# Sharing the low-half subtraction of the softmax weights between VectorE and GpSimd, with a separate completion semaphore for each half of a head

A Trainium2 kernel in raw Bass, reviewed for correctness before it was run.

## The reference

~~~python
import numpy as np
import jax
import jax.numpy as jnp
def _softmax(x, axis=-1):
    return jax.nn.softmax(x, axis=axis)
def _gelu(x):
    return jax.nn.gelu(x, approximate=True)
def _silu(x):
    return jax.nn.silu(x)
def _sigmoid(x):
    return jax.nn.sigmoid(x)
def _layernorm(x, axis=-1, eps=1e-05):
    m = jnp.mean(x, axis=axis, keepdims=True)
    v = jnp.var(x, axis=axis, keepdims=True)
    return (x - m) / jnp.sqrt(v + eps)
def _scatter_add(tgt, idx, src, axis=0):
    return tgt.at[idx].add(src)
def _segment_sum(src, seg, n):
    return jax.ops.segment_sum(src, seg, n)
kernel_name = 'mk_perceiver_d1_seqx_r2_7561ce'
def setup_inputs(seed: int=0):
    np.random.seed(seed)
    _w = jnp.asarray
    def _rec_inputs():
        import jax
        import jax.numpy as jnp
        _rk = jax.random.key(seed)
        x = -0.0002928 + 1 * jax.random.normal(jax.random.fold_in(_rk, 1), (2, 128, 512), jnp.float32)
        _lenS = 128 - jax.random.randint(jax.random.fold_in(_rk, 7), (2,), 0, max(1, 128 // 4) + 1, jnp.int32)
        _lenS2 = 2048 - jax.random.randint(jax.random.fold_in(_rk, 8), (2,), 0, max(1, 2048 // 4) + 1, jnp.int32)
        _ctx_1024P = jax.random.normal(jax.random.fold_in(_rk, 11), (2, 16, 512), jnp.float32)
        _ctx_1024c = jax.random.dirichlet(jax.random.fold_in(_rk, 511), 0.3 * jnp.ones((16,), jnp.float32), (2, 2048))
        _ctx_1024t = jnp.einsum('bsk,bkd->bsd', _ctx_1024c, _ctx_1024P)
        _ctx_1024t = _ctx_1024t * jax.lax.rsqrt(jnp.mean(jnp.square(_ctx_1024t)) + 1e-12) * 0.953939
        ctx_1024 = -1.39393e-06 + 0.999914 * (_ctx_1024t + 0.3 * jax.random.normal(jax.random.fold_in(_rk, 611), (2, 2048, 512), jnp.float32))
        return (x, ctx_1024)
    x, ctx_1024 = _rec_inputs()
    def _L0_xattn_setup():
        import jax, jax.numpy as jnp
        import numpy as np
        D_MODEL = 512
        N_HEAD = 16
        D_HEAD = D_MODEL // N_HEAD
        B, Q, K = (2, 1024, 1024)
        key = jax.random.key(seed)
        ks = jax.random.split(key, 11)
        s = 1.0 / np.sqrt(D_MODEL)
        return {'q': jax.random.normal(ks[0], (B, Q, D_MODEL), jnp.float32), 'k': jax.random.normal(ks[1], (B, K, D_MODEL), jnp.float32), 'v': jax.random.normal(ks[2], (B, K, D_MODEL), jnp.float32), 'Wq': jax.random.normal(ks[3], (D_MODEL, D_MODEL), jnp.float32) * s, 'bq': jnp.zeros((D_MODEL,), jnp.float32), 'Wk': jax.random.normal(ks[4], (D_MODEL, D_MODEL), jnp.float32) * s, 'bk': jnp.zeros((D_MODEL,), jnp.float32), 'Wv': jax.random.normal(ks[5], (D_MODEL, D_MODEL), jnp.float32) * s, 'bv': jnp.zeros((D_MODEL,), jnp.float32), 'Wo': jax.random.normal(ks[6], (D_MODEL, D_MODEL), jnp.float32) * s, 'bo': jnp.zeros((D_MODEL,), jnp.float32)}
    _L0_xattn_all = _L0_xattn_setup()
    _L0_xattn_in = {k: v for k, v in _L0_xattn_all.items() if k in ('Wq', 'bq', 'Wk', 'bk', 'Wv', 'bv', 'Wo', 'bo')}
    del _L0_xattn_all
    def _L0_attn_setup():
        import jax, jax.numpy as jnp
        import numpy as np
        DIMS = 512
        HEADS = 16
        HEAD_DIM = DIMS // HEADS
        key = jax.random.key(seed)
        k_x, k_q, k_k, k_v = jax.random.split(key, 4)
        scale = 1.0 / np.sqrt(DIMS)
        return {'input_seq_embs': jax.random.normal(k_x, (4, 2048, DIMS), dtype=jnp.float32), 'W_Q': jax.random.normal(k_q, (DIMS, DIMS), dtype=jnp.float32) * scale, 'W_K': jax.random.normal(k_k, (DIMS, DIMS), dtype=jnp.float32) * scale, 'W_V': jax.random.normal(k_v, (DIMS, DIMS), dtype=jnp.float32) * scale}
    _L0_attn_all = _L0_attn_setup()
    _L0_attn_in = {k: v for k, v in _L0_attn_all.items() if k in ('W_Q', 'W_K', 'W_V')}
    del _L0_attn_all
    def _L0_ffn_setup():
        import jax, jax.numpy as jnp
        import numpy as np
        DIM = 512
        def _reference_tuple_inner(x, W_r, W_k, W_v, mu_r, mu_k):
            B, T, C = x.shape
            x_prev = jnp.concatenate([jnp.zeros((B, 1, C), x.dtype), x[:, :-1, :]], axis=1)
            xr = mu_r * x + (1.0 - mu_r) * x_prev
            xk = mu_k * x + (1.0 - mu_k) * x_prev
            r = jax.nn.sigmoid(jnp.einsum('btc,dc->btd', xr, W_r))
            k = jnp.einsum('btc,dc->btd', xk, W_k)
            k_act = jnp.square(jax.nn.relu(k))
            out = r * jnp.einsum('btc,dc->btd', k_act, W_v)
            new_state = x[:, -1, :]
            return (out, new_state)
        key = jax.random.key(seed)
        ks = jax.random.split(key, 6)
        B, T, C = (8, 1024, DIM)
        x = jax.random.normal(ks[0], (B, T, C), dtype=jnp.float32)
        s = 1.0 / np.sqrt(C)
        W_r = jax.random.uniform(ks[1], (C, C), jnp.float32, -s, s)
        W_k = jax.random.uniform(ks[2], (C, C), jnp.float32, -s, s)
        W_v = jax.random.uniform(ks[3], (C, C), jnp.float32, -s, s)
        mu_r = jax.random.uniform(ks[4], (C,), jnp.float32)
        mu_k = jax.random.uniform(ks[5], (C,), jnp.float32)
        return {'x': x, 'W_r': W_r, 'W_k': W_k, 'W_v': W_v, 'mu_r': mu_r, 'mu_k': mu_k}
    _L0_ffn_all = _L0_ffn_setup()
    _L0_ffn_in = {k: v for k, v in _L0_ffn_all.items() if k in ('W_r', 'W_k', 'W_v', 'mu_r', 'mu_k')}
    del _L0_ffn_all
    return {'x': x, 'ctx_1024': ctx_1024, 'L0_xattn_Wq': _L0_xattn_in['Wq'], 'L0_xattn_bq': _L0_xattn_in['bq'], 'L0_xattn_Wk': _L0_xattn_in['Wk'], 'L0_xattn_bk': _L0_xattn_in['bk'], 'L0_xattn_Wv': _L0_xattn_in['Wv'], 'L0_xattn_bv': _L0_xattn_in['bv'], 'L0_xattn_Wo': _L0_xattn_in['Wo'], 'L0_xattn_bo': _L0_xattn_in['bo'], 'L0_attn_W_Q': _L0_attn_in['W_Q'], 'L0_attn_W_K': _L0_attn_in['W_K'], 'L0_attn_W_V': _L0_attn_in['W_V'], 'L0_ffn_W_r': _L0_ffn_in['W_r'], 'L0_ffn_W_k': _L0_ffn_in['W_k'], 'L0_ffn_W_v': _L0_ffn_in['W_v'], 'L0_ffn_mu_r': _L0_ffn_in['mu_r'], 'L0_ffn_mu_k': _L0_ffn_in['mu_k']}
def reference(x, ctx_1024, L0_xattn_Wq, L0_xattn_bq, L0_xattn_Wk, L0_xattn_bk, L0_xattn_Wv, L0_xattn_bv, L0_xattn_Wo, L0_xattn_bo, L0_attn_W_Q, L0_attn_W_K, L0_attn_W_V, L0_ffn_W_r, L0_ffn_W_k, L0_ffn_W_v, L0_ffn_mu_r, L0_ffn_mu_k):
    import jax
    import jax.numpy as jnp
    def _L0_xattn_ref(q, k, v, Wq, bq, Wk, bk, Wv, bv, Wo, bo):
        import jax, jax.numpy as jnp
        import numpy as np
        D_MODEL = 512
        N_HEAD = 16
        D_HEAD = D_MODEL // N_HEAD
        B, Q, K = (2, 1024, 1024)
        Bq, Qlen, D = q.shape
        Klen = k.shape[1]
        qh = (q @ Wq + bq).reshape(Bq, Qlen, N_HEAD, D_HEAD).transpose(0, 2, 1, 3)
        kh = (k @ Wk + bk).reshape(Bq, Klen, N_HEAD, D_HEAD).transpose(0, 2, 1, 3)
        vh = (v @ Wv + bv).reshape(Bq, Klen, N_HEAD, D_HEAD).transpose(0, 2, 1, 3)
        logits = jnp.einsum('bhqd,bhkd->bhqk', qh, kh) / np.sqrt(D_HEAD).astype(np.float32)
        attn = jax.nn.softmax(logits, axis=-1)
        out = jnp.einsum('bhqk,bhkd->bhqd', attn, vh)
        out = out.transpose(0, 2, 1, 3).reshape(Bq, Qlen, D)
        return out @ Wo + bo
    def _L0_attn_ref(input_seq_embs, W_Q, W_K, W_V):
        import jax, jax.numpy as jnp
        import numpy as np
        DIMS = 512
        HEADS = 16
        HEAD_DIM = DIMS // HEADS
        B, L, d = input_seq_embs.shape
        H, hd = (HEADS, HEAD_DIM)
        Q = (input_seq_embs @ W_Q.T).reshape(B, L, H, hd)
        K = (input_seq_embs @ W_K.T).reshape(B, L, H, hd)
        V = (input_seq_embs @ W_V.T).reshape(B, L, H, hd)
        sK = jax.nn.softmax(jnp.swapaxes(K, -1, -2), axis=-1)
        tran_V = jnp.einsum('bldh,blhe->blde', sK, V)
        out = jnp.einsum('blhd,blde->blhe', jax.nn.softmax(Q, axis=-1), tran_V)
        return out.reshape(B, L, d)
    def _L0_ffn_ref(x, W_r, W_k, W_v, mu_r, mu_k):
        import jax, jax.numpy as jnp
        import numpy as np
        DIM = 512
        def _reference_tuple_inner(x, W_r, W_k, W_v, mu_r, mu_k):
            B, T, C = x.shape
            x_prev = jnp.concatenate([jnp.zeros((B, 1, C), x.dtype), x[:, :-1, :]], axis=1)
            xr = mu_r * x + (1.0 - mu_r) * x_prev
            xk = mu_k * x + (1.0 - mu_k) * x_prev
            r = jax.nn.sigmoid(jnp.einsum('btc,dc->btd', xr, W_r))
            k = jnp.einsum('btc,dc->btd', xk, W_k)
            k_act = jnp.square(jax.nn.relu(k))
            out = r * jnp.einsum('btc,dc->btd', k_act, W_v)
            new_state = x[:, -1, :]
            return (out, new_state)
        return _reference_tuple_inner(x, W_r, W_k, W_v, mu_r, mu_k)[0]
    x = x + _L0_xattn_ref(_layernorm(x, axis=-1), ctx_1024, ctx_1024, L0_xattn_Wq, L0_xattn_bq, L0_xattn_Wk, L0_xattn_bk, L0_xattn_Wv, L0_xattn_bv, L0_xattn_Wo, L0_xattn_bo)
    x = x + _L0_attn_ref(_layernorm(x, axis=-1), L0_attn_W_Q, L0_attn_W_K, L0_attn_W_V)
    x = x + _L0_ffn_ref(_layernorm(x, axis=-1), L0_ffn_W_r, L0_ffn_W_k, L0_ffn_W_v, L0_ffn_mu_r, L0_ffn_mu_k)
    return x
_drawn_inputs = setup_inputs
def setup_inputs(seed=0):
    import zlib
    import numpy as np
    out = dict(_drawn_inputs(seed))
    spreads = {'L0_xattn_bq': (0.0, 0.403),
     'L0_xattn_bk': (0.0, 0.8),
     'L0_xattn_bv': (0.0, 0.1),
     'L0_xattn_bo': (0.0, 0.1)}
    factors = {'L0_ffn_W_r': 3.149, 'L0_ffn_mu_r': 7.721}
    for name, (base, spread) in spreads.items():
        noise = np.random.default_rng([zlib.crc32(name.encode()), seed]).standard_normal(out[name].shape)
        drawn = base * np.exp(spread * noise) if base else spread * noise
        out[name] = jnp.asarray(drawn.astype(out[name].dtype))
    for name, factor in factors.items():
        out[name] = (out[name] * factor).astype(out[name].dtype)
    return out
~~~

## The kernel before

This version passed the check below.

Parts that the change does not touch are left out, as marked.

~~~python
from contextlib import ExitStack
import concourse.bass as bass
from concourse import mybir
F32 = mybir.dt.float32
F32R = mybir.dt.float32r
BF16 = mybir.dt.bfloat16
F16 = mybir.dt.float16
ALU = mybir.AluOpType
ACT = mybir.ActivationFunctionType
AX_X = mybir.AxisListType.X
P = 128
B = 2
LQ = 128
D = 512
KT = D // P
LK = 2048
H = 16
HD = D // H
MT = D // P
HPT = P // HD
CH = 512
NCH = LK // CH
TT = CH // P
NKT = LK // P
UNITS = MT + TT
UB = 2
NSLOT = 4
VC = 3 * HD + 1
SR = 3 * HD
HALF = NKT // 2
FH = HALF * LQ
TG = P // H
NG = LQ // TG
EPS = 1e-5
SCALE = 1.0 / HD ** 0.5
LIFT = 14 * 0.6931471805599453 / SCALE
def perceiver(nc, x, ctx_t, wq, wk, wv, wo, w_q, w_k, w_v, f_r, f_k, f_v, cols, rows, ident, mask, out):
    v_dram = nc.dram_tensor("v_rows", [B, LQ, D], F32, kind="Internal").ap()
    wk_lo_dram = nc.dram_tensor("wk_lo_kept", [P, KT * D], F32, kind="Internal").ap()
    o_dram = nc.dram_tensor("mixed_rows", [B, LQ, D], F32, kind="Internal").ap()
    with ExitStack() as ctx:
        def sem(name):
            return ctx.enter_context(nc.semaphore(name))
        base = (nc.sbuf_base + 31) // 32 * 32
        at = [base]
        def place(name, shape, dt, size=None):
            n = 1
            for s in shape[1:]:
                n *= s
            n *= 2 if dt in (BF16, F16) else 4
            t = nc.alloc_sbuf_tensor_at(name, shape, dt, offset=at[0])
            at[0] += (n + 31) // 32 * 32
# ... lines 53 to 71 left out
        k_stack = place("k_stack", [P, 3, LK], F32R)
        p_full = place("p_full", [P, 2, FH], F32)
        p_hi = place("p_hi", [P, 3, FH], F16)
        p_lo = place("p_lo", [P, 3, FH], F16)
        assert at[0] <= both_end
        at[0] = wk_lo_at
# ... lines 78 to 134 left out
        relu = place("relu", [P, MT, B, LQ], F32)
        ka = place("ka", [P, MT, B, LQ], F32)
        assert at[0] <= v_at + 16384
        at[0] = both_end
        gate = place("gate", [P, B, D], F32)
        fin = place("fin", [P, B, D], F32)
        at[0] = base + 7 * 8192
        a_tt = place("a_tt", [P, B, KT, LQ], F32)
        v_sb = place("v_sb", [P, B, D], F32)
        assert at[0] <= v_at
        at[0] = both_end + 8192
        sq = place("sq", [P, B, D], F32)
        sk = place("sk", [P, B, D], F32)
        at[0] = both_end + 8192 + 8192 + 512
        mx = place("mx", [P, B, 48], F32)
        sm = place("sm", [P, B, 48], F32)
        rs = place("rs", [P, B, 48], F32)
        ps = ctx.enter_context(nc.psum_tensor("ps", [P, 8, 512], F32))
        in_x, in_wq, in_wk, in_wv = sem("in_x"), sem("in_wq"), sem("in_wk"), sem("in_wv")
        in_small = sem("in_small")
        in_chunk = sem("in_chunk")
        q_stacked = sem("q_stacked")
        k_stacked = [sem(f"k_stacked{i}") for i in range(NSLOT)]
        wk_lo_kept = sem("wk_lo_kept")
        wk_lo_back = sem("wk_lo_back")
        eps_set = sem("eps_set")
        const_set = sem("const_set")
        ones_set = sem("ones_set")
        zeros_set = sem("zeros_set")
        exp_loaded = sem("exp_loaded")
        w_hi_set, w_lo_set = sem("w_hi_set"), sem("w_lo_set")
        ln_stat, ln_std, ln_out, ln_t, ln_tc = sem("ln_stat"), sem("ln_std"), sem("ln_out"), sem("ln_t"), sem("ln_tc")
        q_mm, q_out = sem("q_mm"), sem("q_out")
        q_hi_set, q_lo_set = sem("q_hi_set"), sem("q_lo_set")
        c_hi_set, c_lo_set = sem("c_hi_set"), sem("c_lo_set")
        unit_mm = sem("unit_mm")
        unit_hi = sem("unit_hi")
        unit_lo = sem("unit_lo")
        v_mid, v_low = sem("v_mid"), sem("v_low")
        s_mm, s_max = sem("s_mm"), sem("s_max")
        m_red, m_hi, m_lo, m_mm, m_row = sem("m_red"), sem("m_hi"), sem("m_lo"), sem("m_mm"), sem("m_row")
        st_mm, p_exp, p_low, pv_mm = sem("st_mm"), sem("p_exp"), sem("p_low"), sem("pv_mm")
        a_out, dve_chain = sem("a_out"), sem("dve_chain")
        def k_slot(h):
            return k_stack[:, h % NSLOT, :] if h % NSLOT < 3 else k_stack3[:, :]
        def unit_no(b, c, u):
            return (b * NCH + c) * UNITS + u
        def v_units(n):
            return n // UNITS * TT + max(n % UNITS - MT, 0)
        T = {n: sem("t_" + n) for n in (
            "in_w0 in_w1 in_w2 in_w3 in_w4 in_w5 in_w6 in_x in_rows in_mask xo a a_tr a_tc y x1 std ln xn tr tc qkv mx sub "
            "exp v_sb v_st v_ld soft qt_mm q_tc k_tc g_mm g_m o_mm og o_st o_ld x2 std2 xn2 tr2 zero xp prev mix_k mix_r k_mm r_mm "
            "relu ka gate f_mm f_mul fin out chain pool om").split()}
        block = ctx.enter_context(nc.Block())
        NU = B * NCH * UNITS
        @block.sync
        def _(sp):
            def load_chunk(n):
                if n:
                    sp.wait_ge(c_hi_set, n)
                    sp.wait_ge(c_lo_set, n)
                if n == NCH:
                    sp.wait_ge(st_mm, 2 * (H - NSLOT + 1))
                sp.dma_start(c_raw[:, :, :], ctx_t[n]).then_inc(in_chunk, 16)
            sp.dma_start(w_raw[:, 0, :, :], wk).then_inc(in_wk, 16)
            load_chunk(0)
            sp.dma_start(w_raw[:, 1, :, :], wv).then_inc(in_wv, 16)
            sp.dma_start(x_in[:, :, :], x.rearrange("(b p) d -> p b d", p=P)).then_inc(in_x, 16)
            sp.dma_start(colt[:, :, :], cols).then_inc(in_small, 16)
            sp.dma_start(id32[:, :], ident).then_inc(in_small, 16)
            sp.dma_start(wq_sb[:, :, :], wq).then_inc(in_wq, 16)
            for b in range(B):
                load_chunk(b * NCH + (b == 0))
                if b == 0:
                    sp.wait_ge(w_lo_set, 1)
                    sp.dma_start(wk_lo_dram, wk_lo[:, :, :].rearrange("p k n -> p (k n)").bitcast(F32)).then_inc(wk_lo_kept, 16)
                else:
                    sp.wait_ge(st_mm, 2 * H * b)
                    sp.wait_ge(wk_lo_kept, 16)
                    sp.dma_start(wk_lo[:, :, :].rearrange("p k n -> p (k n)").bitcast(F32), wk_lo_dram).then_inc(wk_lo_back, 16)
                    load_chunk(b * NCH + 1)
                sp.wait_ge(q_hi_set, b + 1)
                sp.wait_ge(q_lo_set, b + 1)
# ... lines 218 to 229 left out
                for h in range(H):
# ... lines 231 to 233 left out
                    if h >= NSLOT:
                        sp.wait_ge(st_mm, 2 * (g - NSLOT + 1))
                    for r, part in enumerate((k_hi, k_lo, k_hi)):
                        sp.dma_start(k_slot(h)[HD * r:HD * r + HD, :].bitcast(F32),
                                     part[HD * j:HD * j + HD, m, :].bitcast(F32)).then_inc(k_stacked[h % NSLOT], 16)
                if b == B - 1:
                    sp.wait_ge(st_mm, 2 * B * H)
                    sp.dma_start(x_res[:, :, :], x.rearrange("(b p) d -> p b d", p=P)).then_inc(T["in_x"], 16)
                    sp.dma_start(bias_rows[:, :, :], rows).then_inc(T["in_rows"], 16)
# ... lines 243 to 263 left out
        def _(pe):
# ... lines 265 to 279 left out
            def project(b, c, u):
# ... lines 281 to 283 left out
                for i, (wh, xh) in enumerate(((0, 0), (0, 1), (1, 0))):
# ... lines 285 to 288 left out
                    if n == 0 or n == MT:
                        pe.wait_ge(w_lo_set if wh else w_hi_set, 1 + (n == MT))
                    if b and c == 0 and u == 0 and wh:
                        pe.wait_ge(wk_lo_back, 16)
                    for kt in range(KT):
                        if u >= MT:
                            tt = u - MT
                            lhs = (c_lo if xh else c_hi)[:, s, kt, tt * P:tt * P + P]
                            rhs = (wv_lo if wh else wv_hi)[:, kt, :]
                        else:
                            lhs = (wk_lo if wh else wk_hi)[:, kt, u * P:u * P + P]
                            rhs = (c_lo if xh else c_hi)[:, s, kt, :]
                        last = pe.matmul(ps[:, UB + n % 4, :], lhs, rhs, start=i == 0 and kt == 0, stop=i == 2 and kt == KT - 1)
                last.then_inc(unit_mm, 1)
            def scores(b, h, pair):
                g = b * H + h
                if pair == 0:
                    pe.wait_ge(k_stacked[h % NSLOT], 48 * (g // NSLOT + 1))
                    if h < NSLOT:
                        pe.wait_ge(ones_set, NSLOT * b + h + 1)
                    if h == 0:
                        pe.wait_ge(zeros_set, b + 1)
                for i in (2 * pair, 2 * pair + 1):
                    s = 4 * g + i
                    if s >= 2:
                        pe.wait_ge(s_max, s - 1)
                    pe.matmul(ps[:, s % 2, :], q_stack[:, h, :], k_slot(h)[:, i * CH:(i + 1) * CH],
                              start=True, stop=True).then_inc(s_mm, 1)
            def max_row(b, h):
                g = b * H + h
                pe.wait_ge(m_lo, g + 1)
                if g:
                    pe.wait_ge(m_row, g)
                pe.matmul(ps[:, 7, 0:P], m_cols[:, g % 2, :], id_r[:, :], start=True, stop=True).then_inc(m_mm, 1)
            def scores_t(b, h, i):
                g = b * H + h
                x_ = 2 * g + i
                if i == 0:
                    pe.wait_ge(m_row, g + 1)
                if x_ >= 2:
                    pe.wait_ge(p_exp, 2 * (x_ - 1))
                for k in range(HALF):
                    kt = i * HALF + k
                    last = pe.matmul(ps[:, 2 + 2 * (x_ % 2) + k // 4, (k % 4) * LQ:(k % 4) * LQ + LQ],
                                     k_slot(h)[:, kt * P:kt * P + P], q_stack[:, h, :], start=True, stop=True)
                last.then_inc(st_mm, 1)
            def weighted(b, h, i):
                g = b * H + h
                x_ = 2 * g + i
                if g % HPT == 0 and i == 0 and g:
                    pe.wait_ge(a_out, g // HPT)
                col = (h % HPT) * VC
                pe.wait_ge(p_low, x_ + 1)
                for k in range(HALF):
                    kt = i * HALF + k
                    pe.matmul(ps[:, 6, col:col + VC], p_hi[:, x_ % 3, k * LQ:k * LQ + LQ],
                              v_parts[:, kt, h, :], start=kt == 0, stop=False)
                    last = pe.matmul(ps[:, 6, col + HD:col + VC], p_lo[:, x_ % 3, k * LQ:k * LQ + LQ],
                                     v_parts[:, kt, h, HD:VC], start=False, stop=kt == NKT - 1)
                last.then_inc(pv_mm, 1)
            for b in range(B):
                for c in range(NCH):
                    for u in range(UNITS):
                        project(b, c, u)
                        if b == 0 and c == 0 and u == MT - 1:
                            x_transposed()
                        if b == 0 and c == 0 and u == MT + 1:
                            project_q()
                        if c == NCH - 1 and u >= MT + 1:
                            if u == MT + 1:
                                pe.wait_ge(q_stacked, 16 * 12 * (b + 1))
                            if u < UNITS - 1:
                                scores(b, 0, u - MT - 1)
                max_row(b, 0)
                scores(b, 1, 0)
                pe.wait_ge(unit_lo, (b + 1) * NCH * UNITS)
                scores_t(b, 0, 0)
                scores(b, 1, 1)
                scores(b, 2, 0)
                scores_t(b, 0, 1)
                max_row(b, 1)
                scores(b, 2, 1)
                max_row(b, 2)
                pe.wait_ge(v_low, (b + 1) * NCH * TT)
                pe.wait_ge(const_set, 1)
                for h in range(1, H):
                    for i in range(2):
                        scores_t(b, h, i)
                        if h + 2 < H:
                            scores(b, h + 2, i)
                        weighted(b, h - 1, i)
                    if h + 2 < H:
                        max_row(b, h + 2)
                for i in range(2):
# ... lines 383 to 454 left out
            pe.wait_ge(T["ka"], MT)
            for t in range(B):
                gemm(ps[:, t, :], lambda kt: ka[:, kt, t, :], lambda kt: f_v_sb[:, kt, :]).then_inc(T["f_mm"], 1)
        @block.scalar
        def _(act):
            def chunk_hi(n):
                act.wait_ge(in_chunk, 16 * (n + 1))
                if n % NCH >= 2:
                    act.wait_ge(unit_mm, (n - 1) * UNITS)
                elif n >= NCH:
                    act.wait_ge(st_mm, 2 * (n // NCH * H - NSLOT + 2 + n % NCH))
                act.activation(c_hi[:, n % 2, :, :], c_raw[:, :, :], ACT.Copy).then_inc(c_hi_set, 1)
            def x_std():
                act.wait_ge(eps_set, 1)
                for t in range(B):
                    act.wait_ge(ln_stat, t + 1)
                    act.activation(std[:, t:t + 1], mv[:, t, 1:2], ACT.Sqrt, bias=eps[:, :]).then_inc(ln_std, 1)
            def x_transposed():
                for t in range(B):
                    act.wait_ge(ln_t, t + 1)
                    act.activation(xn0_t[:, :, t, :], ps[:, 6 + t, :].rearrange("p (k q) -> p k q", k=KT), ACT.Copy).then_inc(ln_tc, 1)
            def project_q():
                for m in range(MT):
                    act.wait_ge(q_mm, m + 1)
                    act.activation(qa[:, :, m * P:m * P + P],
                                   ps[:, (0, 1, 6, 7)[m], 0:B * LQ].rearrange("p (b q) -> p b q", b=B),
                                   ACT.Identity, bias=colt[:, 0, m:m + 1]).then_inc(q_out, 1)
                act.wait_ge(q_out, MT)
            def q_high(b):
                if b:
                    act.wait_ge(pv_mm, 2 * H * b)
                act.activation(q_hi[:, :], qa[:, b, :], ACT.Copy).then_inc(q_hi_set, 1)
            def v_middle(n):
                v = v_units(n)
                act.wait_ge(unit_lo, n + 1)
                act.activation(v_parts[:, v % NKT, :, 2 * HD:3 * HD],
                               r1[:, v % 2, :].rearrange("p (h e) -> p h e", h=H), ACT.Copy).then_inc(v_mid, 1)
            def exps(g, i):
                x_ = 2 * g + i
                act.wait_ge(st_mm, x_ + 1)
                src = ps[:, 2 + 2 * (x_ % 2):4 + 2 * (x_ % 2), :].rearrange("p b c -> p (b c)")
                if x_ >= 2:
                    act.wait_ge(p_low, x_ - 1)
                act.activation(p_full[:, x_ % 2, :], src, ACT.Exp, scale=SCALE).then_inc(p_exp, 1)
                if x_ >= 3:
                    act.wait_ge(pv_mm, x_ - 2)
                act.activation(p_hi[:, x_ % 3, :], src, ACT.Exp, scale=SCALE).then_inc(p_exp, 1)
            def max_row(b, h):
                g = b * H + h
                act.wait_ge(m_mm, g + 1)
                act.activation(q_stack[SR:P, h, :], ps[SR:P, 7, 0:LQ], ACT.Copy).then_inc(m_row, 1)
            act.wait_ge(in_wk, 16)
            act.activation(wk_hi[:, :, :], w_raw[:, 0, :, :], ACT.Copy).then_inc(w_hi_set, 1)
            chunk_hi(0)
            act.wait_ge(in_wv, 16)
            act.activation(wv_hi[:, :, :], w_raw[:, 1, :, :], ACT.Copy).then_inc(w_hi_set, 1)
            x_std()
            act.wait_ge(in_small, 32)
            for b in range(B):
                if b:
                    chunk_hi(b * NCH)
                    q_high(b)
                for c in range(NCH):
                    for u in range(UNITS):
                        n = unit_no(b, c, u)
                        if c == NCH - 1 and u == MT:
                            if b:
                                act.wait_ge(exp_loaded, b)
                            act.activation(warm[:, :], eps[:, :], ACT.Exp).then_inc(exp_loaded, 1)
                        act.wait_ge(unit_mm, n + 1)
                        if u >= MT:
                            if n == MT:
                                act.wait_ge(w_lo_set, 2)
                            act.activation(v_parts[:, c * TT + u - MT, :, HD:2 * HD],
                                           ps[:, UB + n % 4, :].rearrange("p (h e) -> p h e", h=H), ACT.Copy).then_inc(unit_hi, 1)
                            if u > MT:
                                v_middle(n - 1)
                            if u == UNITS - 1:
                                v_middle(n)
                        else:
                            act.activation(k_hi[:, u, c * CH:(c + 1) * CH], ps[:, UB + n % 4, :], ACT.Identity,
                                           bias=colt[:, 1, u:u + 1]).then_inc(unit_hi, 1)
                        if b == 0 and c == 0 and u == MT - 1:
                            x_transposed()
# ... lines 539 to 562 left out
                act.wait_ge(T["qkv"], 3 * t + 1)
                act.activation(v_sb[:, t, :], ps[:, 4 + 3 * t, :], ACT.Copy).then_inc(T["v_sb"], 1)
                for i, s_ in enumerate((sk, sq)):
                    act.wait_ge(T["sub"], 2 * t + i + 1)
                    act.activation(s_[:, t, :], s_[:, t, :], ACT.Exp).then_inc(T["exp"], 1)
            for t in range(B):
                for i in range(4):
                    act.wait_ge(T["qt_mm"], 8 * t + 2 * i + 1)
                    act.activation(q_t[:, t, :, 4 * i:4 * i + 4].rearrange("p q h -> p h q"),
                                   ps[0:HD, 2, :].rearrange("p (h q) -> p h q", h=4), ACT.Copy).then_inc(T["q_tc"], 1)
                act.wait_ge(T["o_mm"], t + 1)
                act.activation(og[:, t, :, :].rearrange("p g e -> p (g e)"), ps[:, (4, 7)[t], :], ACT.Copy).then_inc(T["og"], 1)
            for t in range(B):
                act.wait_ge(T["x2"], 2 * t + 2)
                act.activation(std[:, t:t + 1], mv[:, t, 1:2], ACT.Sqrt, bias=eps[:, :]).then_inc(T["std2"], 1)
            act.wait_ge(T["zero"], 1)
            for t in range(B):
                act.wait_ge(T["tr2"], t + 1)
                act.activation(xp_t[:, :, t, 1:LQ + 1], ps[:, t, :].rearrange("p (k q) -> p k q", k=KT), ACT.Copy).then_inc(T["xp"], 1)
            act.wait_ge(T["xp"], B)
            act.wait_ge(T["om"], 1)
            for i in (1, 0):
                for kt in range(KT):
                    act.activation(prev[:, i, kt, :, :], xp_t[:, kt, :, 0:LQ], ACT.Copy, scale=om[:, i, kt:kt + 1]).then_inc(T["prev"], 1)
            for m in range(MT):
                act.wait_ge(T["k_mm"], m + 1)
                act.activation(relu[:, m, :, :].rearrange("p b q -> p (b q)"), ps[:, 2 + m, 0:B * LQ], ACT.Relu).then_inc(T["relu"], 1)
            for t in range(B):
                act.wait_ge(T["r_mm"], t + 1)
                act.activation(gate[:, t, :], ps[:, 6 + t, :], ACT.Sigmoid).then_inc(T["gate"], 1)
        @block.vector
        def _(dve):
            chain = [0]
            def link(ins):
                chain[0] += 1
                ins.then_inc(dve_chain, 1)
                dve.wait_ge(dve_chain, chain[0])
            dve.memset(eps[:, :], EPS).then_inc(eps_set, 1)
            def chunk_lo(n):
                dve.wait_ge(c_hi_set, n + 1)
                if n // NCH and n % NCH < 2:
                    dve.wait_ge(p_low if n % NCH == 0 else pv_mm, 2 * H * (n // NCH))
                dve.tensor_tensor(c_lo[:, n % 2, :, :], c_raw[:, :, :], c_hi[:, n % 2, :, :].bitcast(F32),
                                  ALU.subtract).then_inc(c_lo_set, 1)
            def x_norm():
                dve.wait_ge(in_x, 16)
                for t in range(B):
                    link(dve.bn_stats(stat[:, t, :], x_in[:, t, :]))
                    dve.bn_aggr(mv[:, t, :], stat[:, t, :]).then_inc(ln_stat, 1)
                dve.wait_ge(ln_stat, B)
                for t in range(B):
                    dve.wait_ge(ln_std, t + 1)
                    link(dve.reciprocal(rstd[:, t:t + 1], std[:, t:t + 1]))
                    dve.tensor_scalar(xn0[:, t, :], x_in[:, t, :], mv[:, t, 0:1], rstd[:, t:t + 1],
                                      ALU.subtract, ALU.mult).then_inc(ln_out, 1)
                dve.wait_ge(in_small, 32)
                link(dve.tensor_copy(id_r[:, :], id32[:, :]))
            def q_low(b):
                dve.wait_ge(q_hi_set, b + 1)
                dve.tensor_tensor(q_lo[:, :], qa[:, b, :], q_hi[:, :].bitcast(F32), ALU.subtract).then_inc(q_lo_set, 1)
            def maxima(b, h, pair):
                g = b * H + h
                if g and pair == 0:
                    dve.wait_ge(m_lo, g)
                for i in (2 * pair, 2 * pair + 1):
                    dve.wait_ge(s_mm, 4 * g + i + 1)
                    dve.tensor_reduce(pm[:, i:i + 1], ps[:, (4 * g + i) % 2, :], AX_X, ALU.max).then_inc(s_max, 1)
            def maximum(b, h):
                g = b * H + h
                dve.wait_ge(s_max, 4 * g + 4)
                dve.tensor_reduce(m_q[:, :], pm[:, :], AX_X, ALU.max).then_inc(m_red, 1)
                dve.wait_ge(m_red, g + 1)
                if g >= 2:
                    dve.wait_ge(m_mm, g - 1)
                dve.tensor_scalar(m_cols[:, g % 2, SR:SR + 1], m_q[:, :], -1.0, LIFT, ALU.mult, ALU.add).then_inc(m_hi, 1)
                dve.tensor_scalar(pm[:, 0:1], m_q[:, :], -1.0, LIFT, ALU.mult, ALU.add).then_inc(m_hi, 1)
                dve.wait_ge(m_hi, 2 * g + 2)
                dve.tensor_tensor(m_cols[:, g % 2, SR + 1:SR + 2], pm[:, 0:1],
                                  m_cols[:, g % 2, SR:SR + 1].bitcast(F32), ALU.subtract).then_inc(m_lo, 1)
            def lows(b, h, i):
                x_ = 2 * (b * H + h) + i
                dve.wait_ge(p_exp, 2 * (x_ + 1))
                if x_ >= 3:
                    dve.wait_ge(pv_mm, x_ - 2)
                dve.tensor_tensor(p_lo[:, x_ % 3, :], p_full[:, x_ % 2, :], p_hi[:, x_ % 3, :], ALU.subtract).then_inc(p_low, 1)
            def gather(b, m):
                k = b * MT + m
                dve.wait_ge(pv_mm, 2 * HPT * (k + 1))
                acc = ps[:, 6, 0:HPT * VC].rearrange("p (j c) -> p j c", j=HPT)
                dst = qa[:, b, m * P:m * P + P].rearrange("p (j e) -> p j e", j=HPT)
                link(dve.tensor_reduce(dst, acc[:, :, 0:3 * HD].rearrange("p j (c e) -> p j e c", c=3), AX_X, ALU.add))
                link(dve.reciprocal(rec[:, :], acc[:, :, VC - 1]))
                for j in range(HPT):
                    last = dve.tensor_scalar(dst[:, j, :], dst[:, j, :], rec[:, j:j + 1], None, ALU.mult)
                last.then_inc(a_out, 1)
                dve.wait_ge(a_out, k + 1)
            dve.wait_ge(w_hi_set, 1)
            dve.tensor_tensor(wk_lo[:, :, :], w_raw[:, 0, :, :], wk_hi[:, :, :].bitcast(F32), ALU.subtract).then_inc(w_lo_set, 1)
            chunk_lo(0)
            dve.wait_ge(w_hi_set, 2)
            dve.tensor_tensor(wv_lo[:, :, :], w_raw[:, 1, :, :], wv_hi[:, :, :].bitcast(F32), ALU.subtract).then_inc(w_lo_set, 1)
            x_norm()
            for b in range(B):
                if b:
                    chunk_lo(b * NCH)
                    gather(b - 1, MT - 1)
                    q_low(b)
                for c in range(NCH):
                    for u in range(UNITS):
                        n = unit_no(b, c, u)
                        dve.wait_ge(unit_hi, n + 1)
                        if u >= MT:
                            v = v_units(n)
                            if v >= 2:
                                dve.wait_ge(v_low, v - 1)
                            dve.tensor_tensor(r1[:, v % 2, :].rearrange("p (h e) -> p h e", h=H),
                                              ps[:, UB + n % 4, :].rearrange("p (h e) -> p h e", h=H),
                                              v_parts[:, v % NKT, :, HD:2 * HD], ALU.subtract).then_inc(unit_lo, 1)
                        else:
                            dve.scalar_tensor_tensor(k_lo[:, u, c * CH:(c + 1) * CH], ps[:, UB + n % 4, :], colt[:, 1, u:u + 1],
                                                     k_hi[:, u, c * CH:(c + 1) * CH].bitcast(F32),
                                                     ALU.add, ALU.subtract).then_inc(unit_lo, 1)
                        if b == 0 and c == 0 and u == MT + 1:
                            q_low(0)
                        if u == 1 and c + 1 < NCH:
                            chunk_lo(b * NCH + c + 1)
                        if c == NCH - 1 and MT + 1 <= u < UNITS - 1:
                            if b == 0:
                                dve.wait_ge(const_set, 2)
                            maxima(b, 0, u - MT - 1)
                            if u == UNITS - 2:
                                maximum(b, 0)
                maxima(b, 1, 0)
                maxima(b, 1, 1)
                maximum(b, 1)
                for h in range(H):
                    if h >= 5 and (h - 5) % HPT == 0:
                        gather(b, (h - 5) // HPT)
                    if h + 2 < H:
                        maxima(b, h + 2, 0)
                    if h:
                        lows(b, h - 1, 1)
                    if h + 2 < H:
                        maxima(b, h + 2, 1)
                        maximum(b, h + 2)
                    lows(b, h, 0)
                lows(b, H - 1, 1)
            gather(B - 1, MT - 1)
            dve.wait_ge(T["in_rows"], 16)
            for t in range(B):
                dve.tensor_tensor(a_t[:, t, :], qa[:, t, :], bias_rows[:, 0, :], ALU.add).then_inc(T["a"], 1)
            def layernorm(t, src, dst, stat_done, std_done, out_done):
                link(dve.bn_stats(stat[:, t, :], src[:, t, :]))
                dve.bn_aggr(mv[:, t, :], stat[:, t, :]).then_inc(stat_done, 1)
            def normalise(t, src, dst, std_done, out_done):
                dve.wait_ge(std_done, t + 1)
                link(dve.reciprocal(rstd[:, t:t + 1], std[:, t:t + 1]))
                dve.tensor_scalar(dst[:, t, :], src[:, t, :], mv[:, t, 0:1], rstd[:, t:t + 1],
                                  ALU.subtract, ALU.mult).then_inc(out_done, 1)
            dve.wait_ge(T["xo"], 2)
            for t in range(B):
                dve.wait_ge(T["y"], t + 1)
                link(dve.tensor_tensor(x1[:, t, :], ps[:, 2 + t, :], xo[:, t, :], ALU.add))
                layernorm(t, x1, xn1, T["ln"], None, None)
            dve.wait_ge(T["ln"], B)
            for t in range(B):
                normalise(t, x1, xn1, T["std"], T["xn"])
            def groups(t, i):
                bank = (4 + 3 * t + 1 + i) % 8
                s_ = (sk, sq)[i]
                if i == 0:
                    v = lambda a: a.rearrange("p (h e) -> p e h", h=H)
                    lo, hi = 0, HD
                else:
                    v = lambda a: a.rearrange("p (h e) -> p h e", h=H)
                    lo, hi = HD, HD + H
                return v(ps[:, bank, :]), v(s_[:, t, :]), slice(lo, hi)
            def spread(a, n):
                return a.unsqueeze(2).to_broadcast([P, a.shape[1], n])
            dve.wait_ge(m_mm, B * H)
            for t in range(B):
                for i in range(2):
                    dve.wait_ge(T["qkv"], 3 * t + i + 2)
                    src, dst, c = groups(t, i)
                    link(dve.tensor_reduce(mx[:, t, c], src, AX_X, ALU.max))
                    dve.tensor_tensor(dst, src, spread(mx[:, t, c], src.shape[2]), ALU.subtract).then_inc(T["sub"], 1)
            for t in range(B):
                for i in range(2):
# ... lines 751 to 787 left out
                link(dve.tensor_tensor(fin[:, t, :], ps[:, t, :], gate[:, t, :], ALU.mult))
                dve.tensor_tensor(fin[:, t, :], fin[:, t, :], x2[:, t, :], ALU.add).then_inc(T["fin"], 1)
        @block.gpsimd
        def _(pool):
            def v_lowest(n):
                v = v_units(n)
                pool.wait_ge(v_mid, v + 1)
                pool.tensor_tensor(v_parts[:, v % NKT, :, 0:HD], r1[:, v % 2, :].rearrange("p (h e) -> p h e", h=H),
                                   v_parts[:, v % NKT, :, 2 * HD:3 * HD], ALU.subtract).then_inc(v_low, 1)
            def ones(b, i):
                pool.memset(k_slot(i)[SR:P, :].bitcast(F32), 1.0).then_inc(ones_set, 1)
                pool.wait_ge(ones_set, NSLOT * b + i + 1)
            for b in range(B):
                for c in range(NCH):
                    if c == 1:
                        if b:
                            pool.wait_ge(st_mm, 2 * H * b)
                        else:
                            pool.wait_ge(T["om"], 1)
                        pool.wait_ge(v_low, v_units(unit_no(b, c, 0)))
                        pool.memset(q_stack[SR:P, :, :].bitcast(F32), 0.0).then_inc(zeros_set, 1)
                        pool.wait_ge(zeros_set, b + 1)
                    for u in range(MT, UNITS):
                        v_lowest(unit_no(b, c, u))
                        if c == NCH - 1 and u < MT + 2:
                            pool.wait_ge(c_lo_set, (b + 1) * NCH)
                            pool.wait_ge(unit_mm, unit_no(b, c, 0))
                            pool.wait_ge(v_low, v_units(unit_no(b, c, u)) + 1)
                            ones(b, u - MT)
                    if b == 0 and c == 0:
                        pool.wait_ge(q_mm, MT)
                        pool.wait_ge(v_low, TT)
                        pool.memset(v_parts[:, :, :, VC - 1], 1.0).then_inc(const_set, 1)
                        pool.memset(m_cols[:, :, :].bitcast(F32), 0.0).then_inc(const_set, 1)
                        pool.wait_ge(in_small, 32)
                        pool.tensor_scalar(om[:, :, :], colt[:, 2:4, :], -1.0, 1.0, ALU.mult, ALU.add).then_inc(T["om"], 1)
                pool.wait_ge(unit_mm, (b + 1) * NCH * UNITS)
                pool.wait_ge(v_low, (b + 1) * NCH * TT)
                pool.wait_ge(wk_lo_kept, 16)
                ones(b, 2)
                ones(b, 3)
            pool.wait_ge(T["in_x"], 16)
            pool.wait_ge(T["in_rows"], 16)
            for t in range(B):
                pool.tensor_tensor(xo[:, t, :], x_res[:, t, :], bias_rows[:, 1, :], ALU.add).then_inc(T["xo"], 1)
            pool.wait_ge(pv_mm, 2 * B * H)
            pool.memset(xp_t[:, :, :, 0:1], 0.0).then_inc(T["zero"], 1)
def kernel(**inputs):
    import numpy as np
    import concourse.bacc as bacc
    from concourse.bass_utils import run_bass_kernel_spmd
    a = {k: np.asarray(v) for k, v in inputs.items()}
    def tiles(w):
        return np.ascontiguousarray(w.reshape(KT, P, D).transpose(1, 0, 2))
    def col(v):
        return v.reshape(KT, P).T
    ctx_in = a["ctx_1024"].reshape(B * NCH, CH, KT, P).transpose(0, 3, 2, 1)
    block = np.kron(np.eye(TG, dtype=np.float32), np.ones((H, H), np.float32))
    data = {
        "x": a["x"].reshape(B * LQ, D),
        "ctx_t": ctx_in,
        "wq": tiles(a["L0_xattn_Wq"]), "wk": tiles(a["L0_xattn_Wk"]), "wv": tiles(a["L0_xattn_Wv"]),
        "wo": tiles(a["L0_xattn_Wo"]),
        "w_q": tiles(a["L0_attn_W_Q"].T), "w_k": tiles(a["L0_attn_W_K"].T), "w_v": tiles(a["L0_attn_W_V"].T),
        "f_r": tiles(a["L0_ffn_W_r"].T), "f_k": tiles(a["L0_ffn_W_k"].T), "f_v": tiles(a["L0_ffn_W_v"].T),
        "cols": np.stack([col(a["L0_xattn_bq"]), col(a["L0_xattn_bk"]), col(a["L0_ffn_mu_r"]), col(a["L0_ffn_mu_k"])], 1),
        "rows": np.broadcast_to(np.stack([a["L0_xattn_bv"], a["L0_xattn_bo"]])[None], (P, 2, D)),
        "ident": np.eye(P, dtype=np.float32),
        "mask": np.broadcast_to(block[:, None, :], (P, 4, P)),
    }
    nc = bacc.Bacc("TRN2", target_bir_lowering=False, num_devices=1)
    arrays, args = {}, []
    for name, v in data.items():
        v = np.ascontiguousarray(v)
        arrays[f"in_{name}"] = v
        args.append(nc.dram_tensor(f"in_{name}", v.shape, F32, kind="ExternalInput").ap())
    out = nc.dram_tensor("out", [B * LQ, D], F32, kind="ExternalOutput").ap()
    perceiver(nc, *args, out)
    r = run_bass_kernel_spmd(nc, [arrays], core_ids=[0])
    return r.results[0]["out"].reshape(B, LQ, D)
~~~

## The change

Each head's exponentials are split into an fp16 high part and an fp16 remainder, and VectorE computed both remainders of every head alongside the running maxima. The change keeps the first half on VectorE and moves the second half to GpSimd, which is idle during the head loop. `p_low` becomes two semaphores, one per half and per producing engine. The waits in `weighted`, `exps` and `chunk_lo` are rewritten to count heads instead of halves.

~~~diff
--- before.py
+++ after.py
@@ -172,9 +172,10 @@
         unit_lo = sem("unit_lo")
         v_mid, v_low = sem("v_mid"), sem("v_low")
         s_mm, s_max = sem("s_mm"), sem("s_max")
         m_red, m_hi, m_lo, m_mm, m_row = sem("m_red"), sem("m_hi"), sem("m_lo"), sem("m_mm"), sem("m_row")
-        st_mm, p_exp, p_low, pv_mm = sem("st_mm"), sem("p_exp"), sem("p_low"), sem("pv_mm")
+        st_mm, p_exp, pv_mm = sem("st_mm"), sem("p_exp"), sem("pv_mm")
+        p_low = [sem("p_low_first"), sem("p_low_second")]
         a_out, dve_chain = sem("a_out"), sem("dve_chain")
         def k_slot(h):
             return k_stack[:, h % NSLOT, :] if h % NSLOT < 3 else k_stack3[:, :]
         def unit_no(b, c, u):
@@ -337,9 +338,9 @@
                 x_ = 2 * g + i
                 if g % HPT == 0 and i == 0 and g:
                     pe.wait_ge(a_out, g // HPT)
                 col = (h % HPT) * VC
-                pe.wait_ge(p_low, x_ + 1)
+                pe.wait_ge(p_low[i], g + 1)
                 for k in range(HALF):
                     kt = i * HALF + k
                     pe.matmul(ps[:, 6, col:col + VC], p_hi[:, x_ % 3, k * LQ:k * LQ + LQ],
                               v_parts[:, kt, h, :], start=kt == 0, stop=False)
@@ -492,10 +493,10 @@
             def exps(g, i):
                 x_ = 2 * g + i
                 act.wait_ge(st_mm, x_ + 1)
                 src = ps[:, 2 + 2 * (x_ % 2):4 + 2 * (x_ % 2), :].rearrange("p b c -> p (b c)")
-                if x_ >= 2:
-                    act.wait_ge(p_low, x_ - 1)
+                if g:
+                    act.wait_ge(p_low[i], g)
                 act.activation(p_full[:, x_ % 2, :], src, ACT.Exp, scale=SCALE).then_inc(p_exp, 1)
                 if x_ >= 3:
                     act.wait_ge(pv_mm, x_ - 2)
                 act.activation(p_hi[:, x_ % 3, :], src, ACT.Exp, scale=SCALE).then_inc(p_exp, 1)
@@ -600,9 +601,12 @@
             dve.memset(eps[:, :], EPS).then_inc(eps_set, 1)
             def chunk_lo(n):
                 dve.wait_ge(c_hi_set, n + 1)
                 if n // NCH and n % NCH < 2:
-                    dve.wait_ge(p_low if n % NCH == 0 else pv_mm, 2 * H * (n // NCH))
+                    if n % NCH == 0:
+                        dve.wait_ge(p_low[1], H * (n // NCH))
+                    else:
+                        dve.wait_ge(pv_mm, 2 * H * (n // NCH))
                 dve.tensor_tensor(c_lo[:, n % 2, :, :], c_raw[:, :, :], c_hi[:, n % 2, :, :].bitcast(F32),
                                   ALU.subtract).then_inc(c_lo_set, 1)
             def x_norm():
                 dve.wait_ge(in_x, 16)
@@ -638,14 +642,14 @@
                 dve.tensor_scalar(pm[:, 0:1], m_q[:, :], -1.0, LIFT, ALU.mult, ALU.add).then_inc(m_hi, 1)
                 dve.wait_ge(m_hi, 2 * g + 2)
                 dve.tensor_tensor(m_cols[:, g % 2, SR + 1:SR + 2], pm[:, 0:1],
                                   m_cols[:, g % 2, SR:SR + 1].bitcast(F32), ALU.subtract).then_inc(m_lo, 1)
-            def lows(b, h, i):
-                x_ = 2 * (b * H + h) + i
+            def lows(b, h):
+                x_ = 2 * (b * H + h)
                 dve.wait_ge(p_exp, 2 * (x_ + 1))
                 if x_ >= 3:
                     dve.wait_ge(pv_mm, x_ - 2)
-                dve.tensor_tensor(p_lo[:, x_ % 3, :], p_full[:, x_ % 2, :], p_hi[:, x_ % 3, :], ALU.subtract).then_inc(p_low, 1)
+                dve.tensor_tensor(p_lo[:, x_ % 3, :], p_full[:, 0, :], p_hi[:, x_ % 3, :], ALU.subtract).then_inc(p_low[0], 1)
             def gather(b, m):
                 k = b * MT + m
                 dve.wait_ge(pv_mm, 2 * HPT * (k + 1))
                 acc = ps[:, 6, 0:HPT * VC].rearrange("p (j c) -> p j c", j=HPT)
@@ -699,15 +703,12 @@
                     if h >= 5 and (h - 5) % HPT == 0:
                         gather(b, (h - 5) // HPT)
                     if h + 2 < H:
                         maxima(b, h + 2, 0)
-                    if h:
-                        lows(b, h - 1, 1)
                     if h + 2 < H:
                         maxima(b, h + 2, 1)
                         maximum(b, h + 2)
-                    lows(b, h, 0)
-                lows(b, H - 1, 1)
+                    lows(b, h)
             gather(B - 1, MT - 1)
             dve.wait_ge(T["in_rows"], 16)
             for t in range(B):
                 dve.tensor_tensor(a_t[:, t, :], qa[:, t, :], bias_rows[:, 0, :], ALU.add).then_inc(T["a"], 1)
@@ -825,8 +826,14 @@
                 pool.wait_ge(v_low, (b + 1) * NCH * TT)
                 pool.wait_ge(wk_lo_kept, 16)
                 ones(b, 2)
                 ones(b, 3)
+                for h in range(H):
+                    x_ = 2 * (b * H + h) + 1
+                    pool.wait_ge(p_exp, 2 * (x_ + 1))
+                    if x_ >= 3:
+                        pool.wait_ge(pv_mm, x_ - 2)
+                    pool.tensor_tensor(p_lo[:, x_ % 3, :], p_full[:, 1, :], p_hi[:, x_ % 3, :], ALU.subtract).then_inc(p_low[1], 1)
             pool.wait_ge(T["in_x"], 16)
             pool.wait_ge(T["in_rows"], 16)
             for t in range(B):
                 pool.tensor_tensor(xo[:, t, :], x_res[:, t, :], bias_rows[:, 1, :], ALU.add).then_inc(T["xo"], 1)
~~~

## The check

The check is the build for the chip, then a run in the instruction-level simulator with its race detector on. The run must end, and the outputs must be finite and agree with the reference within bounds. The ways it can end:

A. it passes
B. a data race: two accesses to the same memory (SBUF, PSUM or DRAM) that nothing orders, a PSUM bank conflict among them
C. a semaphore race: a wait that different increments can meet, or an increment or clear that is not ordered with a wait and can change what the wait sees
D. deadlock or hang: instructions wait on each other for ever, whether the build finds the cycle, the simulator stops, or the run times out
E. NaN or inf turns up in an output or on the way
F. wrong values: finite, but they differ from the reference by more than the check allows
G. a read of memory that was never written or still holds another tile's data, or an access out of bounds
H. the build refuses the kernel: no space, an operand or instruction that the hardware rules do not allow, or a check of the builder such as low-precision accumulation
I. the chip stops the program with an error

## The review, before the run

**Counts.** `p_low[0]` is raised only by VectorE and `p_low[1]` only by GpSimd, once per head, 32 each over both batches.
- `weighted` waits `p_low[i] >= g + 1`, which is the remainder it reads.
- `exps` waits `p_low[i] >= g` before rewriting `p_full[:, x_ % 2]`. Since `x_ % 2 == i`, this covers the reader one head back.
- No semaphore has mixed producers, so a semaphore race is unlikely.

**p_hi and p_lo, three slots.** Slot `x_ % 3` was last used by `x_ - 3`, which now belongs to the other engine.
- Both producers wait `pv_mm >= x_ - 2`, so `weighted(x_ - 3)` is complete. That matmul itself waited for the other engine's remainder.
- x = 3 on GpSimd reuses slot 0 after `pv_mm >= 1`. x = 0, 1 and 2 are first uses.
- RAW into PE holds because each producer waited `p_exp >= 2 * (x_ + 1)`.

**Deadlock.** VectorE at head h runs maxima(h+2), maximum(h+2), then lows(h).
- PE reaches scores(h+2, 1) after weighted(h-1, 0), which needs lows(h-1), already done. It also needs scores_t(h, 1), hence exps of x = 2h-1, hence GpSimd's remainder of head h-2. That closes without a cycle.
- gather at h = 5 needs `pv_mm >= 8`, and weighted(3, 1) is issued in PE's h = 4 trip.
- GpSimd finishes batch 0's sixteen remainders before batch 1's `v_lowest`. Nothing in those sixteen needs batch 1.

**GpSimd operands.** All are in SBUF, as this engine needs. `v_lowest` already runs a similar subtraction into `v_parts` there. Numerics are the same formula. `ones(b, 3)` is waited for before the new loop.

**Reuse of the p_* bytes by the context chunks.** The placement lines are partly left out, but the waits give the layout.
- `load_chunk(NCH)` and `chunk_hi` wait on `st_mm` counts that match `c_raw` over k_stack slot 0 and `c_hi` over slots 1 and 2.
- `c_lo[:, 0]` is then 8192 bytes over `p_full` (2 x 1024 x 4 = 8192). `c_lo[:, 1]` lies over `p_hi` and `p_lo` slot 0.
- Chunk 5 waits `pv_mm >= 32`, which covers everything.

**Chunk 4 deserves the least trust.** The old wait was `p_low >= 32`: every remainder, both halves, had finished reading `p_full`. The new one is `dve.wait_ge(p_low[1], H * (n // NCH))`, which covers only GpSimd's reads of `p_full[:, 1]`.

VectorE's lows(0, 15), x = 30, reads `p_full[:, 0]` and raises `p_low[0]` to 16. The next VectorE instruction is `chunk_lo(4)`, which overwrites those bytes.

Does any other wait supply `p_low[0] >= 16`?
- GpSimd's x = 31 waits `p_exp >= 64` and `pv_mm >= 29`. The latter means weighted up to x = 28, which saw `p_low[0] >= 15`.
- ACT's exps(15, 0) waits `p_low[0] >= 15`. Its x = 31 waits `st_mm >= 32`, and PE issues that scores_t before weighted(15, 0).
- `c_hi_set >= 5` adds `st_mm >= 28` and a DMA, neither of which knows x = 30.
- `gather(0, 3)` waits `pv_mm >= 32`, but it comes after the write.

So only VectorE's program order separates this read from the overwrite. By timing it is nearly certain to be finished, because GpSimd's x = 31 starts two activations later. The values should therefore be right.

Elsewhere on VectorE the kernel does not rely on program order between a read and an overwrite. `maxima` waits on VectorE's own `m_lo` solely for a write after a read of `pm`, and the old `p_low` wait here served the same purpose. The Trainium skill's VectorE page says that the drain between two VectorE instructions is not a data-visibility fence; its measured case is read-after-write. A detector that orders one engine's instructions only through semaphores will report this pair. One that accepts in-order write-after-read will not.

**Final phase.** The visible `pv_mm >= 64` waits cover both producers through weighted. `xo` was ordered only by `st_mm` before, so it does not lie on the p_* bytes.

Chances: A 0.36, B 0.54, C 0.02, D 0.03, E 0.01, F 0.02, G 0.01, H 0.01, I 0.00.

Forecast: B.

## The result

The version failed with a data race.

~~~text
RaceCondition: Single-core race (core 0)
WRITE(c_lo_58) without proper synchronization with prior op READ(p_full_62) which is DVE instruction #211, but this WRITE is only synchronized with DVE instructions through #210.
Prior Instruction I-4770 : DVE TensorTensor wait:S[pv_mm]>=28 out=[dt.float16@p_lo_64_set:[[3072, 128], [1, 1024]]] in=[dt.float32@p_full_62_set:[[2048, 128], [1, 1024]], dt.float16@p_hi_63_set:[[3072, 128], [1, 1024]]] op=AluOpType.subtract  update:S[p_low_first]++1
Current Instruction I-4773 : DVE TensorTensor wait:S[p_low_second]>=16 out=[dt.float32r@c_lo_58_set:[[4096, 128], [1, 2048]]] in=[dt.float32@c_raw_56_set:[[2048, 128], [1, 2048]], dt.float32@c_hi_57_set:[[4096, 128], [1, 2048]]] op=AluOpType.subtract  update:S[c_lo_set]++1
~~~

## The repair

A later version passed the same check. Against the failing version:

~~~diff
--- before.py
+++ after.py
@@ -597,18 +597,19 @@
             def link(ins):
                 chain[0] += 1
                 ins.then_inc(dve_chain, 1)
                 dve.wait_ge(dve_chain, chain[0])
             dve.memset(eps[:, :], EPS).then_inc(eps_set, 1)
             def chunk_lo(n):
                 dve.wait_ge(c_hi_set, n + 1)
                 if n // NCH and n % NCH < 2:
                     if n % NCH == 0:
+                        dve.wait_ge(p_low[0], H * (n // NCH))
                         dve.wait_ge(p_low[1], H * (n // NCH))
                     else:
                         dve.wait_ge(pv_mm, 2 * H * (n // NCH))
                 dve.tensor_tensor(c_lo[:, n % 2, :, :], c_raw[:, :, :], c_hi[:, n % 2, :, :].bitcast(F32),
                                   ALU.subtract).then_inc(c_lo_set, 1)
             def x_norm():
                 dve.wait_ge(in_x, 16)
                 for t in range(B):
                     link(dve.bn_stats(stat[:, t, :], x_in[:, t, :]))
~~~

## Why

The fault is in `chunk_lo`. When `n % NCH == 0`, the changed code waits only for `dve.wait_ge(p_low[1], H * (n // NCH))`.

Before the change there was one counter, `p_low`, raised 32 times per batch by VectorE. A wait for 32 therefore meant that all 32 subtractions of batch 0 were complete, both halves of every head. The change split the counter in two: `p_low[0]` for the first halves on VectorE and `p_low[1]` for the second halves on GpSimd. The wait in `chunk_lo` kept only the second.

The tool's two instructions can be placed by their waits.
- **The prior one** waits `pv_mm` >= 28. In `lows` that value is `x_ - 2`, so `x_` is 30: head 15 of batch 0. It reads `p_full[:, 0, :]` and raises `p_low_first`, to 16.
- **The current one** waits `p_low_second` >= 16, which is `H * (n // NCH)` with n = 4, the first chunk of batch 1. It writes `c_lo[:, 0, :, :]`. The report says that this write overlaps the bytes of `p_full` that the prior one read, so the two tensors share memory.

In code order on VectorE, `lows(0, 15)` comes last in batch 0's head loop and `chunk_lo(4)` opens batch 1. `gather(0, 3)`, whose `pv_mm` wait would have covered the read, follows the write.

The waits that do stand before the write reach only one head back. GpSimd's subtraction for x = 31 waits `pv_mm` >= 29, so `weighted` is complete for x = 0 to 28. Its matmuls for x = 28 waited `p_low[0]` >= 15, which is `lows(0, 14)`. None of the waits before the write leads back to the sixteenth increment of `p_low[0]`; the matmul that waits for it, `weighted` for x = 30, is not among what they imply. This fits the tool's words that the write is synchronised through VectorE instruction 210 and not 211: no VectorE arithmetic stands between `lows(0, 14)` and `lows(0, 15)`, because head 15 has no maxima and no gather. The detector did not accept the engine's program order as an order between the read and the write.

The repair is one line, `dve.wait_ge(p_low[0], H * (n // NCH))`. Only VectorE raises `p_low[0]`, once per head, so the count 16 is reached only when `lows(0, 15)` has completed. That orders the read before the overwrite. It is a true order, not a way round the check, and it cannot hang, since `lows(0, 15)` stands earlier on the same engine and does not depend on `chunk_lo(4)`.

The old `p_low[1]` line must stay as well: it orders GpSimd's last reads of `p_full[:, 1, :]`, which the first counter does not cover (through `pv_mm` >= 28 it leads back only to `p_low[1]` >= 14). Dropping it was not run.

The rest of the change has nothing to do with the report. The GpSimd loop, `lows`, `weighted`, `exps` and the `pv_mm` branch for chunk 5 are the same in the version that passed.

The evidence does not settle the exact byte placement, because those lines are left out. It also does not show whether the failing version's values would have been right, since the run stopped at the race.

## On a chip

Harm is unlikely but not excluded: the read is issued before the write on the same engine, and the write also waits for GpSimd's x = 31 subtraction, which needs two more activations after the exponentials that `lows(0, 15)` needs. The Trainium skill's VectorE page warns that the drain is no data-visibility fence between two VectorE instructions, but its measured failures are reads after writes, so the case of a write after a read rests here on issue order and timing and was not run on a chip.

## The review in hindsight

The review was right and named the exact pair: `lows(0, 15)` reading `p_full[:, 0]` against `chunk_lo(4)` writing over it.

The deciding step was to ask "Does any other wait supply `p_low[0] >= 16`?" and to follow each remaining wait with numbers. It found that GpSimd's `pv_mm >= 29` leads back only to `p_low[0] >= 15`, one head short. The tool's "through #210" against #211 says the same.

The doubt it left open was whether the detector takes one engine's program order as an order, which is why passing kept 0.36. It weighed that with the right evidence from the code: in `maxima`, `dve.wait_ge(m_lo, g)` makes VectorE wait on its own semaphore before `pm` is rewritten. The placement of `c_lo` over `p_full` was inferred from waits and sizes, with the placement lines left out; the report confirms the overlap itself.

## What to carry to other kernels

When one completion counter is split by producer, revisit every wait on the old counter and list which reads or writes it vouched for; a consumer that needed all of them must wait on every new counter, or on something that implies it, as the `pv_mm` wait for chunk 5 does here (for the arithmetic of the consumer's own engine, an explicit drain on that engine serves too). Include accesses made by the waiting engine itself, because program order on that engine did not satisfy this race detector for a write after a read. To see whether another wait covers the gap, follow each one back to the last increment it implies and compare the number with the one needed.
